# A change to a kernel

A Trainium2 kernel in raw Bass. Each change is traced through the code before it is run; then its result is given, and at the end why.

## The inputs

From the reference program:

~~~python
kernel_name = 'mk_adj_ffn_d2_adj_r2_1b211c'
~~~

The reference program's inputs, by name, type and shape:

~~~text
x: float32 [32, 256, 256]
adj: int32 [32, 256, 256]
L0_gnn_Wq: float32 [256, 256]
L0_gnn_bq: float32 [256]
L0_gnn_Wk: float32 [256, 256]
L0_gnn_bk: float32 [256]
L0_gnn_Wv: float32 [256, 256]
L0_gnn_bv: float32 [256]
L0_gnn_Wo: float32 [256, 256]
L0_gnn_bo: float32 [256]
L0_ffn_W_f: float32 [512, 256]
L0_ffn_b_f: float32 [256]
L0_ffn_W_i: float32 [512, 256]
L0_ffn_b_i: float32 [256]
L0_ffn_W_c: float32 [512, 256]
L0_ffn_b_c: float32 [256]
L0_ffn_W_o: float32 [512, 256]
L0_ffn_b_o: float32 [256]
L1_gnn_attn_w: float32 [3, 512]
L1_gnn_attn_b: float32 [3]
L1_gnn_W1: float32 [3, 256, 1024]
L1_gnn_b1: float32 [3, 1024]
L1_gnn_W2: float32 [3, 1024, 256]
L1_gnn_b2: float32 [3, 256]
L1_gnn_g1: float32 [3, 256]
L1_gnn_beta1: float32 [3, 256]
L1_gnn_g2: float32 [3, 256]
L1_gnn_beta2: float32 [3, 256]
L1_ffn_weight: float32 [256, 256]
~~~

## The kernel

This version passes the check below. Parts that the changes do not touch are left out, as marked.

~~~python
from contextlib import ExitStack
import concourse.bass as bass
from concourse import mybir
F32 = mybir.dt.float32
BF16 = mybir.dt.bfloat16
I32 = mybir.dt.int32
ALU = mybir.AluOpType
ACT = mybir.ActivationFunctionType
AX = mybir.AxisListType
P = 128
B, N, D = 32, 256, 256
NT = N // P
KC = D // P
H, HD = 8, 32
HG = P // HD
L = 3
FF = 4 * D
MC = FF // P
# ... lines 19 to 25 left out
def after(eng, sem, value):
    if isinstance(value, int) and value <= 0:
        return
    eng.wait_ge(sem, value)
def alone(eng, sem, value, passed):
    eng.wait_ge(sem, value)
    eng.sem_inc(passed, 1)
# ... lines 33 to 50 left out
def attention_phase(nc, t, a):
    with ExitStack() as ctx:
# ... lines 53 to 56 left out
        def sem(name):
            return ctx.enter_context(nc.semaphore("a_" + name))
# ... lines 59 to 78 left out
        weights_in, rows_in, bqs_done = sem("weights_in"), sem("rows_in"), sem("bqs_done")
        x_in, adj_in = sem("x_in"), sem("adj_in")
        selfadj_done, mask_done = sem("selfadj_done"), sem("mask_done")
        stats1_done, mv1_done, veps1_done, rstd1_done, xn_done = (
            sem(n) for n in ("stats1_done", "mv1_done", "veps1_done", "rstd1_done", "xn_done"))
        stats2_done, mv2_done, veps2_done, rstd2_done, xn2_done = (
            sem(n) for n in ("stats2_done", "mv2_done", "veps2_done", "rstd2_done", "xn2_done"))
        xnT_ps, xnT_done, xn2T_ps, xn2T_done = sem("xnT_ps"), sem("xnT_done"), sem("xn2T_ps"), sem("xn2T_done")
        q_ps, k_ps, v_ps = sem("q_ps"), sem("k_ps"), sem("v_ps")
        q_done, k_done, v_done = sem("q_done"), sem("k_done"), sem("v_done")
        scores_ps, max_done, probs_done = sem("scores_ps"), sem("max_done"), sem("probs_done")
        turned_ps, even_done, odd_done = sem("turned_ps"), sem("even_done"), sem("odd_done")
        heads_ps, rden_done, heads_done = sem("heads_ps"), sem("rden_done"), sem("heads_done")
        proj_ps, gated_done, x_done = sem("proj_ps"), sem("gated_done"), sem("x_done")
        passed = sem("passed")
        with nc.Block() as block:
            @block.sync
            def _(sp):
# ... lines 97 to 104 left out
                with nc.allow_non_contiguous_dma(reason="bias columns"):
                    sp.dma_start(bq_col[:, :], a["L0_gnn_bq"].rearrange("(c p) -> p c", p=P)).then_inc(rows_in, 16)
                    sp.dma_start(bk_col[:, :], a["L0_gnn_bk"].rearrange("(c p) -> p c", p=P)).then_inc(rows_in, 16)
                sp.dma_start(bv_row[:, :], a["L0_gnn_bv"].partition_broadcast(P)).then_inc(rows_in, 16)
                sp.dma_start(bo_row[:, :], a["L0_gnn_bo"].partition_broadcast(P)).then_inc(rows_in, 16)
                with sp.Fori(1, B) as b:
                    load(b)
            @block.gpsimd
            def _(pool):
                def rsqrt1(b):
                    pool.wait_ge(mv1_done, b + 1)
                    pool.tensor_tensor(veps1[:, :, 0], mv1[:, :, 1], t.eps[:, :], ALU.add).then_inc(veps1_done, 1)
                    pool.wait_ge(veps1_done, b + 1)
                    pool.tensor_tensor(rstd1[:, :, 0], veps1[:, :, 0], t.power[:, :], ALU.pow).then_inc(rstd1_done, 1)
                def rsqrt2(b):
                    pool.wait_ge(mv2_done, b + 1)
                    pool.tensor_tensor(veps2[:, :, 0], mv2[:, :, 1], t.eps[:, :], ALU.add).then_inc(veps2_done, 1)
                    pool.wait_ge(veps2_done, b + 1)
                    pool.tensor_tensor(rstd2[:, :, 0], veps2[:, :, 0], t.power[:, :], ALU.pow).then_inc(rstd2_done, 1)
                rsqrt1(0)
                with pool.Fori(0, B - 1) as b:
                    rsqrt1(b + 1)
# ... lines 127 to 129 left out
            def _(act):
# ... lines 131 to 171 left out
                with act.Fori(1, B - 1) as b:
# ... lines 173 to 175 left out
            def _(dve):
                def masks(b):
# ... lines 178 to 181 left out
                    for it in range(NT):
                        own, rest = slice(it * P, (it + 1) * P), slice((1 - it) * P, (2 - it) * P)
                        dve.tensor_tensor(selfadj[:, it, own], adj[:, it, own], t.ident[:, :], ALU.add)
# ... lines 185 to 198 left out
                def norm1(b):
                    dve.wait_ge(rstd1_done, b + 1)
                    after(dve, xnT_ps, b)
                    for it in range(NT):
                        last = dve.tensor_scalar(xn[:, it, :], t.x[:, b, it, :], mv1[:, it, 0:1], rstd1[:, it, :],
                                                 ALU.subtract, ALU.mult)
                    last.then_inc(xn_done, 1)
                def v_out(b):
                    dve.wait_ge(v_ps, b + 1)
                    for it in range(NT):
                        last = dve.tensor_tensor(v[:, it, :], v_bank[:, it * D:(it + 1) * D], bv_row[:, :], ALU.add)
                    last.then_inc(v_done, 1)
                def largest(b, h):
                    dve.wait_ge(scores_ps, b * H + h + 1)
                    dve.tensor_reduce(nmax[:, h, :], score_bank[h % 2][:, :].rearrange("p (t k) -> p t k", t=NT), AX.X,
                                      ALU.max, negate=True).then_inc(max_done, 1)
# ... lines 215 to 224 left out
                def residual(b):
                    dve.wait_ge(proj_ps, b + 1)
                    after(dve, xn2T_ps, b)
                    for it in range(NT):
                        last = dve.tensor_tensor(gated[:, it, :], head_bank[:, it * D:(it + 1) * D], bo_row[:, :], ALU.add)
                    last.then_inc(gated_done, 1)
                    dve.wait_ge(gated_done, b + 1)
                    dve.scalar_tensor_tensor(out=t.x[:, b, :, :], in0=gated[:, :, :], scalar=0.0, in1=t.x[:, b, :, :],
                                             op0=ALU.max, op1=ALU.add).then_inc(x_done, 1)
                    alone(dve, x_done, b + 1, passed)
                    for it in range(NT):
                        last = dve.bn_stats(stats2[:, it, :], t.x[:, b, it, :])
                    last.then_inc(stats2_done, 1)
                    alone(dve, stats2_done, b + 1, passed)
                    for it in range(NT):
                        last = dve.bn_aggr(mv2[:, it, :], stats2[:, it, :])
                    last.then_inc(mv2_done, 1)
                def norm2(b):
                    dve.wait_ge(rstd2_done, b + 1)
                    for it in range(NT):
                        last = dve.tensor_scalar(xn2[:, it, :], t.x[:, b, it, :], mv2[:, it, 0:1], rstd2[:, it, :],
                                                 ALU.subtract, ALU.mult)
                    last.then_inc(xn2_done, 1)
# ... lines 248 to 250 left out
                def graph(b, has_prev, has_next):
                    largest(b, 0)
                    largest(b, 1)
                    if has_prev:
                        norm2(b - 1)
                    largest(b, 2)
                    odd_out(b, 1)
                    largest(b, 3)
# ... lines 259 to 262 left out
                    largest(b, 4)
                    odd_out(b, 3)
                    largest(b, 5)
                    heads_out(b, 0)
                    if has_next:
                        norm1(b + 1)
                    largest(b, 6)
                    odd_out(b, 5)
                    largest(b, 7)
# ... lines 272 to 275 left out
                    residual(b)
# ... lines 277 to 279 left out
                norm1(0)
# ... lines 281 to 285 left out
                with dve.Fori(1, B - 1) as b:
                    graph(b, True, True)
                graph(B - 1, True, False)
                norm2(B - 1)
                xn2T_out(B - 1)
            @block.tensor
            def _(pe):
# ... lines 293 to 302 left out
                def turn_xn2(b):
                    pe.wait_ge(xn2_done, b + 1)
                    pe.wait_ge(k_done, min(b + 2, B) if isinstance(b, int) else b + 2)
# ... lines 306 to 322 left out
                def scores(b, h):
                    if h == 0:
                        pe.wait_ge(q_done, b + 1)
                        pe.wait_ge(k_done, b + 1)
                        pe.wait_ge(mask_done, b + 1)
                    after(pe, probs_done, b * H + h - 1)
                    o, c, bank = HD * (h % HG), h // HG, score_bank[h % 2]
                    pe.matmul(bank[:, :], t.identb[:, :], mask[:, :], start=True, stop=False, skip_group_check=True)
                    for it in range(NT):
                        last = pe.matmul(bank[:, it * N:(it + 1) * N], qT[o:o + HD, c, it * P:(it + 1) * P],
                                         kT[o:o + HD, c, :], start=False, stop=True, skip_group_check=True)
                    last.then_inc(scores_ps, 1)
                def turn_probs(b, h):
                    pe.wait_ge(probs_done, b * H + h + 1)
                    after(pe, odd_done if h % 2 else even_done, b * (H // 2) + h // 2)
                    for kt in range(NT):
                        for it in range(NT):
                            last = pe.transpose(turn_bank[h % 2][:, kt * N + it * P:kt * N + (it + 1) * P],
                                                probs[h % 2][:, it, kt * P:(kt + 1) * P], t.ident[:, :])
                    last.then_inc(turned_ps, 1)
# ... lines 343 to 366 left out
                def graph(b, has_prev, has_next):
                    scores(b, 0)
                    scores(b, 1)
                    turn_probs(b, 0)
                    scores(b, 2)
                    turn_probs(b, 1)
                    scores(b, 3)
                    if has_prev:
                        turn_xn2(b - 1)
                    turn_probs(b, 2)
                    scores(b, 4)
                    turn_probs(b, 3)
                    scores(b, 5)
                    weigh(b, 0)
                    turn_probs(b, 4)
                    scores(b, 6)
                    turn_probs(b, 5)
                    scores(b, 7)
                    if has_next:
                        turn_xn(b + 1)
                    turn_probs(b, 6)
                    turn_probs(b, 7)
# ... lines 389 to 399 left out
                with pe.Fori(1, B - 1) as b:
# ... lines 401 to 403 left out
def lstm_phase(nc, t, a, hidden):
    with ExitStack() as ctx:
        def sb(name, shape, dt=F32):
            return ctx.enter_context(nc.sbuf_tensor("l_" + name, shape, dt))
        def sem(name):
            return ctx.enter_context(nc.semaphore("l_" + name))
# ... lines 410 to 418 left out
        weights_in = sem("weights_in")
        xt_done, xt_free, hT_done = sem("xt_done"), sem("xt_free"), sem("hT_done")
        gates_ps, fi_done, cand_done, og_done, tanh_done = (
            sem(n) for n in ("gates_ps", "fi_done", "cand_done", "og_done", "tanh_done"))
        fresh_done, cell_done, h_done = sem("fresh_done"), sem("cell_done"), sem("h_done")
        stored = [sem("stored0"), sem("stored1")]
# ... lines 425 to 427 left out
        with nc.Block() as block:
            @block.sync
            def _(sp):
                for g, n in enumerate(names):
# ... lines 432 to 434 left out
                    for j in range(Q):
# ... lines 436 to 438 left out
                        sp.dma_start(bias[part, g, :], b[j * HQ:(j + 1) * HQ].partition_broadcast(B)).then_inc(weights_in, 16)
                with sp.Fori(0, N // STEPS) as s:
                    for half in range(2):
                        sp.wait_ge(h_done, s * STEPS + (half + 1) * SEG)
# ... lines 443 to 448 left out
            def _(pool):
                with pool.Fori(0, N // 2) as s:
# ... lines 451 to 454 left out
            def _(pe):
                def step(n, u):
# ... lines 457 to 465 left out
                    pe.wait_ge(hT_done, n + 1)
# ... lines 467 to 474 left out
                with pe.Fori(0, N // STEPS) as s:
# ... lines 476 to 478 left out
            def _(act):
# ... lines 480 to 487 left out
                with act.Fori(0, N // STEPS) as s:
# ... lines 489 to 491 left out
            def _(dve):
                def step(s, u):
# ... lines 494 to 500 left out
                    dve.tensor_tensor(cell[:, :], kept[:, :], fresh[:, :], ALU.add).then_inc(cell_done, 1)
# ... lines 502 to 505 left out
                    dve.tensor_tensor(hs[half][:, u % SEG, :], og[:, :], tanh_c[:, :], ALU.mult).then_inc(h_done, 1)
                    dve.wait_ge(h_done, n + 1)
                    dve.transpose(hT[:, :, :], hs[half][:, u % SEG, :]).then_inc(hT_done, 1)
                dve.memset(cell[:, :], 0.0).then_inc(cell_done, 1)
                dve.memset(hT[:, :, :], 0.0).then_inc(hT_done, 1)
                with dve.Fori(0, N // STEPS) as s:
                    for u in range(STEPS):
                        step(s, u)
def nodes_phase(nc, t, a, hidden):
    with ExitStack() as ctx:
        def sb(name, shape, dt=F32):
            return ctx.enter_context(nc.sbuf_tensor("n_" + name, shape, dt))
        def sem(name):
            return ctx.enter_context(nc.semaphore("n_" + name))
# ... lines 520 to 524 left out
        aw_in, product_done = sem("aw_in"), sem("product_done")
        hs_in, x_done, stats_done, mv_done, veps_done, rstd_done, norm_done = (
            [sem(f"{n}{i}") for i in range(2)]
            for n in ("hs_in", "x_done", "stats_done", "mv_done", "veps_done", "rstd_done", "norm_done"))
        passed = sem("passed")
        with nc.Block() as block:
            @block.sync
            def _(sp):
                sp.dma_start(aw[:, :, :], a["L1_gnn_attn_w"][0].rearrange("(s d) -> s d", s=2).partition_broadcast(P)
                             ).then_inc(aw_in, 16)
                with sp.Fori(0, B // 2) as g:
# ... lines 536 to 540 left out
            def _(pool):
                with pool.Fori(0, B // 2) as g:
                    for i in range(2):
                        b = g * 2 + i
                        pool.wait_ge(hs_in[i], g * 16 + 16)
                        pool.tensor_tensor(t.x[:, b, :, :], t.x[:, b, :, :], hs[i][:, :, :], ALU.add).then_inc(x_done[i], 1)
                    for i in range(2):
                        pool.wait_ge(mv_done[i], g + 1)
                        pool.tensor_tensor(veps[i][:, :, 0], mv[i][:, :, 1], t.eps[:, :], ALU.add).then_inc(veps_done[i], 1)
# ... lines 550 to 552 left out
            def _(dve):
                dve.wait_ge(aw_in, 16)
                with dve.Fori(0, B // 2) as g:
# ... lines 556 to 578 left out
def gnn_phase(nc, t, a):
    with ExitStack() as ctx:
# ... lines 581 to 584 left out
        def sem(name):
            return ctx.enter_context(nc.semaphore("g_" + name))
        w1, w2 = sb("w1", [P, KC, FF]), sb("w2", [P, MC, D])
        aw = sb("aw", [P, 2, D])
        g1_row, beta1_row, b2_row, g2_row, beta2_row = (
            sb(n, [P, D]) for n in ("g1_row", "beta1_row", "b2_row", "g2_row", "beta2_row"))
        g1_col, beta1_col, b1_col, ab_col = sb("g1_col", [P, KC]), sb("beta1_col", [P, KC]), sb("b1_col", [P, MC]), sb("ab_col", [P, 1])
        diag = sb("diag", [P, NT, P])
        own, top, lead = sb("own", [P, NT]), sb("top", [P, NT]), sb("lead", [P, NT])
        most, shift, shift2 = sb("most", [P, NT]), sb("shift", [P, NT]), sb("shift2", [P, NT])
        probs = sb("probs", [P, NT, N])
        total, rtotal = sb("total", [P, NT]), sb("rtotal", [P, NT])
        probsT = sb("probsT", [P, NT, N])
        r1, h, hT = sb("r1", [P, NT, D]), sb("h", [P, NT, D]), sb("hT", [P, KC, N])
        steep = r1
        act1 = sb("act1", [P, MC, N])
        r2 = sb("r2", [P, NT, D])
        product = sb("product", [P, D])
        stats1, mv1, veps1, rstd1 = (sb(n, [P, NT, w]) for n, w in (("stats1", 6), ("mv1", 2), ("veps1", 1), ("rstd1", 1)))
        stats2, mv2, veps2, rstd2 = (sb(n, [P, NT, w]) for n, w in (("stats2", 6), ("mv2", 2), ("veps2", 1), ("rstd2", 1)))
        score_bank, turn_bank, agg_bank, ff_bank = ps("S"), ps("T"), ps("A"), ps("F")
        hidden_bank = [ps(f"H{q}") for q in range(MC // 2)]
        NB = MC // 2
        att_in, ffn_in = sem("att_in"), sem("ffn_in")
        ATT_IN, FFN_IN = 6 * 16, 6 * 16
# ... lines 610 to 631 stand in the diff
            def _(sp):
                for l in range(L):
                    after(sp, h_done, l * B)
                    after(sp, hT_done, l * B)
                    row = lambda name, dst, done: sp.dma_start(dst[:, :], a[name][l].partition_broadcast(P)).then_inc(done, 16)
                    row("L1_gnn_g1", g1_row, att_in)
                    row("L1_gnn_beta1", beta1_row, att_in)
                    row("L1_gnn_b2", b2_row, att_in)
                    with nc.allow_non_contiguous_dma(reason="columns"):
                        sp.dma_start(g1_col[:, :], a["L1_gnn_g1"][l].rearrange("(c p) -> p c", p=P)).then_inc(att_in, 16)
                        sp.dma_start(beta1_col[:, :], a["L1_gnn_beta1"][l].rearrange("(c p) -> p c", p=P)).then_inc(att_in, 16)
                        sp.dma_start(ab_col[:, :], a["L1_gnn_attn_b"][l:l + 1].partition_broadcast(P)).then_inc(att_in, 16)
                    after(sp, ff_ps, l * B)
                    after(sp, nodes_done, l * B)
                    sp.wait_ge(pair_done, (l + 1) * B)
                    sp.dma_start(w1[:, :, :], a["L1_gnn_W1"][l].rearrange("(c p) n -> p c n", p=P)).then_inc(ffn_in, 16)
                    sp.dma_start(w2[:, :, :], a["L1_gnn_W2"][l].rearrange("(c p) n -> p c n", p=P)).then_inc(ffn_in, 16)
                    with nc.allow_non_contiguous_dma(reason="columns"):
                        sp.dma_start(b1_col[:, :], a["L1_gnn_b1"][l].rearrange("(c p) -> p c", p=P)).then_inc(ffn_in, 16)
                    row("L1_gnn_g2", g2_row, ffn_in)
                    row("L1_gnn_beta2", beta2_row, ffn_in)
                    sp.dma_start(aw[:, :, :], a["L1_gnn_attn_w"][min(l + 1, L - 1)].rearrange("(s d) -> s d", s=2
# ... lines 654 to 660 stand in the diff
                    pool.wait_ge(veps1_done, n + 1)
# ... lines 662 to 682 stand in the diff
                    pool.wait_ge(veps2_done, n + 1)
                    pool.tensor_tensor(rstd2[:, :, 0], veps2[:, :, 0], t.power[:, :], ALU.pow).then_inc(rstd2_done, 1)
                    pool.wait_ge(norm2_done, n + 1)
                    pool.wait_ge(ffn_in, (l + 1) * FFN_IN)
                    for it in range(NT):
                        last = pool.tensor_tensor(r2[:, it, :], r2[:, it, :], g2_row[:, :], ALU.mult)
                    last.then_inc(scaled_done, 1)
                    pool.wait_ge(scaled_done, n + 1)
# ... lines 691 to 704 stand in the diff
                    n = l * B + b
                    act.wait_ge(shift_done, n + 1)
                    after(act, turned_ps, n)
                    after(act, hT_ps, n)
                    after(act, h_done, n)
                    for it in range(NT):
                        act.activation(probs[:, it, :], score_bank[:, it * N:(it + 1) * N], ACT.Exp, bias=shift[:, it:it + 1])
                        last = act.activation(steep[:, it, :], score_bank[:, it * N:(it + 1) * N], ACT.Exp,
                                              bias=shift2[:, it:it + 1], scale=0.2)
                    last.then_inc(exp_done, 1)
                def feed(l, b):
                    n = l * B + b
                    act.wait_ge(ffn_in, (l + 1) * FFN_IN)
                    after(act, ff_ps, n)
                    for q in range(NB):
                        act.wait_ge(hidden_ps, n * NB + q + 1)
                        for i in range(2):
# ... lines 722 to 734 stand in the diff
                    after(dve, scores_ps, n)
                    for it in range(NT):
                        last = dve.tensor_scalar(diag[:, it, :], t.ident[:, :], pair[:, it, 1:2], None, ALU.mult)
# ... lines 738 to 743 stand in the diff
                    dve.wait_ge(top_done, n + 1)
                    dve.wait_ge(own_done, n + 1)
                    dve.tensor_tensor(lead[:, :], top[:, :], own[:, :], ALU.add).then_inc(lead_done, 1)
                    dve.wait_ge(lead_done, n + 1)
                    dve.scalar_tensor_tensor(out=most[:, :], in0=lead[:, :], scalar=0.2, in1=lead[:, :], op0=ALU.mult,
                                             op1=ALU.max).then_inc(most_done, 1)
                    dve.wait_ge(most_done, n + 1)
                    after(dve, exp_done, n)
# ... lines 752 to 757 stand in the diff
                                                        in1=steep[:, it, :], op0=ALU.mult, op1=ALU.max,
                                                        accum_out=total[:, it:it + 1])
# ... lines 760 to 768 stand in the diff
                    after(dve, h_done, n)
                    for it in range(NT):
                        last = dve.scalar_tensor_tensor(out=r1[:, it, :], in0=agg_bank[:, it * D:(it + 1) * D],
                                                        scalar=rtotal[:, it:it + 1], in1=t.nodes[:, b, it, :],
                                                        op0=ALU.mult, op1=ALU.add)
                    last.then_inc(r1_done, 1)
                    alone(dve, r1_done, n + 1, passed)
                    for it in range(NT):
                        last = dve.bn_stats(stats1[:, it, :], r1[:, it, :])
                    last.then_inc(stats1_done, 1)
# ... lines 779 to 782 left out
                    dve.wait_ge(rstd1_done, n + 1)
# ... lines 784 to 786 left out
                    last.then_inc(norm1_done, 1)
                    dve.wait_ge(hT_ps, n + 1)
                    after(dve, hidden_ps, n * NB)
                    for c in range(KC):
                        last = dve.tensor_scalar(hT[:, c, :], turn_bank[:, c * N:(c + 1) * N], g1_col[:, c:c + 1],
                                                 beta1_col[:, c:c + 1], ALU.mult, ALU.add)
                    last.then_inc(hT_done, 1)
                def feed(l, b):
                    n = l * B + b
                    dve.wait_ge(ff_ps, n + 1)
                    dve.wait_ge(h_done, n + 1)
                    after(dve, nodes_done, n)
                    dve.tensor_tensor(r2[:, :, :], ff_bank[:, :].rearrange("p (t d) -> p t d", t=NT), h[:, :, :],
                                      ALU.add).then_inc(r2_done, 1)
                    alone(dve, r2_done, n + 1, passed)
                    for it in range(NT):
                        last = dve.bn_stats(stats2[:, it, :], r2[:, it, :])
                    last.then_inc(stats2_done, 1)
                    alone(dve, stats2_done, n + 1, passed)
# ... lines 806 to 816 stand in the diff
                        it, s = k // 2, k % 2
                        dve.wait_ge(product_done, n * (2 * NT - 1) + k) if k < 2 * NT - 1 else dve.wait_ge(product_done, (n + 1) * (2 * NT - 1))
                        if k == 0:
                            dve.wait_ge(pair_done, B + n)
                        ins = dve.scalar_tensor_tensor(out=product[:, :], in0=t.nodes[:, b, it, :], scalar=1.0,
# ... lines 822 to 832 stand in the diff
                    n = l * B + b
                    pe.wait_ge(diag_done, n + 1)
                    after(pe, exp_done, n)
                    pe.matmul(score_bank[:, :], t.identb[:, :], t.gmask[:, b, :], start=True, stop=False,
                              skip_group_check=True)
                    for it in range(NT):
                        for jt in range(NT):
                            last = pe.matmul(score_bank[:, it * N + jt * P:it * N + (jt + 1) * P], t.ones[:, :],
                                             diag[:, jt, :], start=False, stop=True, skip_group_check=True)
                    last.then_inc(scores_ps, 1)
                def turn_probs(l, b):
                    n = l * B + b
                    pe.wait_ge(probs_done, n + 1)
                    after(pe, hT_done, n)
                    for jt in range(NT):
                        for it in range(NT):
                            last = pe.transpose(turn_bank[:, jt * N + it * P:jt * N + (it + 1) * P],
                                                probs[:, it, jt * P:(jt + 1) * P], t.ident[:, :])
                    last.then_inc(turned_ps, 1)
                def aggregate(l, b):
                    n = l * B + b
                    pe.wait_ge(turned_done, n + 1)
                    after(pe, r1_done, n)
                    for it in range(NT):
                        for jt in range(NT):
                            last = pe.matmul(agg_bank[:, it * D:(it + 1) * D], probsT[:, jt, it * P:(it + 1) * P],
                                             t.nodes[:, b, jt, :], start=(jt == 0), stop=(jt == NT - 1))
                    last.then_inc(agg_ps, 1)
                def turn_h(l, b):
                    n = l * B + b
                    pe.wait_ge(norm1_done, n + 1)
                    pe.wait_ge(turned_done, n + 1)
                    for c in range(KC):
                        for it in range(NT):
                            last = pe.transpose(turn_bank[:, c * N + it * P:c * N + (it + 1) * P],
                                                r1[:, it, c * P:(c + 1) * P], t.ident[:, :])
                    last.then_inc(hT_ps, 1)
                def up(l, b, banks):
                    n = l * B + b
                    if banks[0] == 0:
                        pe.wait_ge(hT_done, n + 1)
                        pe.wait_ge(ffn_in, (l + 1) * FFN_IN)
                        after(pe, gelu_done, n * NB)
                    for q in banks:
                        for i in range(2):
                            m = 2 * q + i
                            for c in range(KC):
                                last = pe.matmul(hidden_bank[q][:, i * N:(i + 1) * N], w1[:, c, m * P:(m + 1) * P],
                                                 hT[:, c, :], start=(c == 0), stop=(c == KC - 1))
                        last.then_inc(hidden_ps, 1)
                def down(l, b, banks):
                    n = l * B + b
                    if banks[0] == 0:
                        after(pe, r2_done, n)
                    for q in banks:
                        pe.wait_ge(gelu_done, n * NB + q + 1)
                        for i in range(2):
                            m = 2 * q + i
                            for it in range(NT):
                                last = pe.matmul(ff_bank[:, it * D:(it + 1) * D], act1[:, m, it * P:(it + 1) * P],
                                                 w2[:, m, :], start=(m == 0 and it == 0), stop=(m == MC - 1),
# ... lines 894 to 918 stand in the diff
    EXPONENT, HALF = 0x7F800000, 0x00400000
    U32 = mybir.dt.uint32
    with ExitStack() as ctx:
        def sb(name, shape, dt=F32):
            return ctx.enter_context(nc.sbuf_tensor("q_" + name, shape, dt))
        def sem(name):
            return ctx.enter_context(nc.semaphore("q_" + name))
        weight, wstep, wsum = (sb(n, [P, KC, D]) for n in ("weight", "wstep", "wsum"))
        wq = sb("wq", [P, KC, D], BF16)
        most, mosts, tops = sb("most", [P, 2]), sb("mosts", [P, B]), sb("tops", [P, 2])
# ... lines 929 to 937 left out
        weight_in, most_done, tops_done, math_done, wq_done, wchain = (
            sem(n) for n in ("weight_in", "most_done", "tops_done", "math_done", "wq_done", "wchain"))
        (x_done, stats_done, mv_done, veps_done, rstd_done, norm_done, scaled_done, val_done, power_done, step_done,
         sum_done, xq_done, turned_ps, turned_done, out_ps, res_done, stored) = ([sem(f"{n}{i}") for i in range(2)] for n in (
# ... lines 942 to 944 left out
        passed = sem("passed")
        with nc.Block() as block:
            @block.sync
            def _(sp):
                sp.dma_start(weight[:, :, :], a["L1_ffn_weight"].rearrange("(c p) n -> p c n", p=P)).then_inc(weight_in, 16)
                with sp.Fori(0, G) as g:
# ... lines 951 to 956 left out
            def _(pool):
                with pool.Fori(0, G) as g:
                    for i in range(2):
                        b = g * 2 + i
                        pool.tensor_tensor(t.x[:, b, :, :], t.x[:, b, :, :], t.nodes[:, b, :, :], ALU.add).then_inc(x_done[i], 1)
                    for i in range(2):
                        pool.wait_ge(mv_done[i], g + 1)
                        pool.tensor_tensor(veps[i][:, :, 0], mv[i][:, :, 1], t.eps[:, :], ALU.add).then_inc(veps_done[i], 1)
# ... lines 965 to 968 left out
                with pool.Fori(0, G) as g:
                    for i in range(2):
                        pool.wait_ge(step_done[i], g + 1)
                        pool.tensor_tensor(total[i][:, :, :], val[i][:, :, :], step_of[i][:, :, :], ALU.add).then_inc(sum_done[i], 1)
# ... lines 973 to 976 left out
            def _(act):
                with act.Fori(0, G) as g:
# ... lines 979 to 983 left out
            def _(pe):
                pe.wait_ge(wq_done, 1)
                with pe.Fori(0, G) as g:
# ... lines 987 to 1002 left out
            def _(dve):
                with dve.Fori(0, G) as g:
# ... lines 1005 to 1048 left out
                dve.tensor_tensor(wsum[:, :, :], weight[:, :, :], wstep[:, :, :], ALU.add).then_inc(wchain, 1)
# ... lines 1050 to 1064 left out
                def result(g, i):
                    dve.wait_ge(out_ps[i], g + 1)
                    dve.wait_ge(stored[i], g * 16)
                    dve.scalar_tensor_tensor(out=res[i][:, :, :], in0=out_bank[i][:, :].rearrange("p (t d) -> p t d", t=NT),
                                             scalar=oscale[:, 0:1], in1=t.x[:, g * 2 + i, :, :], op0=ALU.mult,
                                             op1=ALU.add).then_inc(res_done[i], 1)
                with dve.Fori(0, G) as g:
# ... lines 1072 to 1096 left out
_INS = ['x', 'adj', 'L0_gnn_Wq', 'L0_gnn_bq', 'L0_gnn_Wk', 'L0_gnn_bk', 'L0_gnn_Wv', 'L0_gnn_bv', 'L0_gnn_Wo',
        'L0_gnn_bo', 'L0_ffn_W_f', 'L0_ffn_b_f', 'L0_ffn_W_i', 'L0_ffn_b_i', 'L0_ffn_W_c', 'L0_ffn_b_c',
        'L0_ffn_W_o', 'L0_ffn_b_o', 'L1_gnn_attn_w', 'L1_gnn_attn_b', 'L1_gnn_W1', 'L1_gnn_b1', 'L1_gnn_W2',
        'L1_gnn_b2', 'L1_gnn_g1', 'L1_gnn_beta1', 'L1_gnn_g2', 'L1_gnn_beta2', 'L1_ffn_weight']
# ... lines 1101 to 1115 left out
~~~

## The check

Each version is built for the chip and then run in the instruction-level simulator with its race detector on. The run must end, and the outputs must be finite and agree with the reference within bounds. A version can fail by a data race, a semaphore race, a deadlock, NaN or inf, wrong values, a read of memory that it has not written, or a refusal by the build. The simulator fills memory that was never written with NaN and refuses most reads of bytes that still belong to an earlier tile.

## Change 1, to the kernel above

~~~diff
--- before.py
+++ after.py
@@ -610,22 +610,26 @@
         pair_done, nodes_done = sem("pair_done"), sem("nodes_done")
         (diag_done, scores_ps, own_done, top_done, lead_done, most_done, shift_done, exp_done, probs_done,
          rtotal_done, turned_ps, turned_done, agg_ps, r1_done, stats1_done, mv1_done, veps1_done, rstd1_done,
-         norm1_done, hg_done, hb_done, h_done, hT_ps, hT_done, hidden_ps, gelu_done, ff_ps, r2_done, stats2_done,
+         norm1_done, hg_done, h_done, hT_ps, hT_done, hidden_ps, gelu_done, ff_ps, r2_done, stats2_done,
          mv2_done, veps2_done, rstd2_done, norm2_done, scaled_done, product_done) = (sem(n) for n in (
             "diag_done", "scores_ps", "own_done", "top_done", "lead_done", "most_done", "shift_done", "exp_done",
             "probs_done", "rtotal_done", "turned_ps", "turned_done", "agg_ps", "r1_done", "stats1_done", "mv1_done",
-            "veps1_done", "rstd1_done", "norm1_done", "hg_done", "hb_done", "h_done", "hT_ps", "hT_done",
+            "veps1_done", "rstd1_done", "norm1_done", "hg_done", "h_done", "hT_ps", "hT_done",
             "hidden_ps", "gelu_done", "ff_ps", "r2_done", "stats2_done", "mv2_done", "veps2_done", "rstd2_done",
             "norm2_done", "scaled_done", "product_done"))
-        def walk(eng, attend, both, feed):
-            attend(0, 0)
+        rows_done = sem("rows_done")
+        def walk(eng, start, body, end):
+            start((0, 0))
+            body((0, 1), (0, 0), None)
             with eng.Fori(0, L - 1) as l:
-                with eng.Fori(0, B - 1) as b:
-                    both(l, b, l, b + 1)
-                both(l, B - 1, l + 1, 0)
-            with eng.Fori(0, B - 1) as b:
-                both(L - 1, b, L - 1, b + 1)
-            feed(L - 1, B - 1)
+                with eng.Fori(1, B - 1) as b:
+                    body((l, b + 1), (l, b), (l, b - 1))
+                body((l + 1, 0), (l, B - 1), (l, B - 2))
+                body((l + 1, 1), (l + 1, 0), (l, B - 1))
+            with eng.Fori(1, B - 1) as b:
+                body((L - 1, b + 1), (L - 1, b), (L - 1, b - 1))
+            body(None, (L - 1, B - 1), (L - 1, B - 2))
+            end((L - 1, B - 1))
         passed = sem("passed")
         with nc.Block() as block:
             @block.sync
@@ -654,7 +658,7 @@
                                  ).partition_broadcast(P)).then_inc(ffn_in, 16)
             @block.gpsimd
             def _(pool):
-                def attend(l, b):
+                def rsqrt1(l, b):
                     n = l * B + b
                     pool.wait_ge(mv1_done, n + 1)
                     pool.tensor_tensor(veps1[:, :, 0], mv1[:, :, 1], t.eps[:, :], ALU.add).then_inc(veps1_done, 1)
@@ -662,21 +666,20 @@
                     pool.tensor_tensor(rstd1[:, :, 0], veps1[:, :, 0], t.power[:, :], ALU.pow).then_inc(rstd1_done, 1)
                 def residual(l, b):
                     n = l * B + b
+                    if isinstance(b, int) and b == 0:
+                        pool.wait_ge(att_in, (l + 1) * ATT_IN)
+                        pool.tensor_tensor(beta1_row[:, :], beta1_row[:, :], b2_row[:, :], ALU.add).then_inc(rows_done, 1)
                     pool.wait_ge(norm1_done, n + 1)
-                    pool.wait_ge(att_in, (l + 1) * ATT_IN)
                     after(pool, r2_done, n)
                     for it in range(NT):
                         last = pool.tensor_tensor(h[:, it, :], r1[:, it, :], g1_row[:, :], ALU.mult)
                     last.then_inc(hg_done, 1)
                     pool.wait_ge(hg_done, n + 1)
+                    pool.wait_ge(rows_done, l + 1)
                     for it in range(NT):
                         last = pool.tensor_tensor(h[:, it, :], h[:, it, :], beta1_row[:, :], ALU.add)
-                    last.then_inc(hb_done, 1)
-                    pool.wait_ge(hb_done, n + 1)
-                    for it in range(NT):
-                        last = pool.tensor_tensor(h[:, it, :], h[:, it, :], b2_row[:, :], ALU.add)
                     last.then_inc(h_done, 1)
-                def feed(l, b):
+                def finish(l, b):
                     n = l * B + b
                     pool.wait_ge(mv2_done, n + 1)
                     pool.tensor_tensor(veps2[:, :, 0], mv2[:, :, 1], t.eps[:, :], ALU.add).then_inc(veps2_done, 1)
@@ -691,14 +694,13 @@
                     for it in range(NT):
                         last = pool.tensor_tensor(t.nodes[:, b, it, :], r2[:, it, :], beta2_row[:, :], ALU.add)
                     last.then_inc(nodes_done, 1)
-                def first(l, b):
-                    attend(l, b)
-                    residual(l, b)
-                def both(l, b, l1, b1):
-                    attend(l1, b1)
-                    residual(l1, b1)
-                    feed(l, b)
-                walk(pool, first, both, feed)
+                def body(ahead, now, behind):
+                    residual(*now)
+                    if behind:
+                        finish(*behind)
+                    if ahead:
+                        rsqrt1(*ahead)
+                walk(pool, lambda at: rsqrt1(*at), body, lambda at: finish(*at))
             @block.scalar
             def _(act):
                 def attend(l, b):
@@ -722,13 +724,14 @@
                             last = act.activation(act1[:, 2 * q + i, :], hidden_bank[q][:, i * N:(i + 1) * N], ACT.Gelu,
                                                   bias=b1_col[:, 2 * q + i:2 * q + i + 1])
                         last.then_inc(gelu_done, 1)
-                def both(l, b, l1, b1):
-                    attend(l1, b1)
-                    feed(l, b)
-                walk(act, attend, both, feed)
+                def body(ahead, now, behind):
+                    if ahead:
+                        attend(*ahead)
+                    feed(*now)
+                walk(act, lambda at: attend(*at), body, lambda at: None)
             @block.vector
             def _(dve):
-                def attend(l, b):
+                def as_neighbour(l, b):
                     n = l * B + b
                     pair = t.pair[:, b, :, :]
                     dve.wait_ge(pair_done, n + 1)
@@ -738,6 +741,8 @@
                     last.then_inc(diag_done, 1)
                     dve.wait_ge(att_in, (l + 1) * ATT_IN)
                     dve.tensor_scalar(own[:, :], pair[:, :, 0], ab_col[:, 0:1], None, ALU.add).then_inc(own_done, 1)
+                def largest(l, b):
+                    n = l * B + b
                     dve.wait_ge(scores_ps, n + 1)
                     dve.tensor_reduce(top[:, :], score_bank[:, :].rearrange("p (t k) -> p t k", t=NT), AX.X,
                                       ALU.max).then_inc(top_done, 1)
@@ -752,6 +757,8 @@
                     dve.tensor_tensor(shift[:, :], own[:, :], most[:, :], ALU.subtract)
                     dve.scalar_tensor_tensor(out=shift2[:, :], in0=own[:, :], scalar=0.2, in1=most[:, :], op0=ALU.mult,
                                              op1=ALU.subtract).then_inc(shift_done, 1)
+                def larger(l, b):
+                    n = l * B + b
                     dve.wait_ge(exp_done, n + 1)
                     for it in range(NT):
                         last = dve.scalar_tensor_tensor(out=probs[:, it, :], in0=probs[:, it, :], scalar=1.0,
@@ -760,9 +767,13 @@
                     last.then_inc(probs_done, 1)
                     dve.wait_ge(probs_done, n + 1)
                     dve.reciprocal(rtotal[:, :], total[:, :]).then_inc(rtotal_done, 1)
+                def turned(l, b):
+                    n = l * B + b
                     dve.wait_ge(turned_ps, n + 1)
                     after(dve, agg_ps, n)
                     dve.tensor_copy(probsT[:, :, :], turn_bank[:, :]).then_inc(turned_done, 1)
+                def norm1(l, b):
+                    n = l * B + b
                     dve.wait_ge(agg_ps, n + 1)
                     dve.wait_ge(rtotal_done, n + 1)
                     after(dve, hT_ps, n)
@@ -806,11 +817,15 @@
                     for it in range(NT):
                         last = dve.bn_aggr(mv2[:, it, :], stats2[:, it, :])
                     last.then_inc(mv2_done, 1)
+                def norm2(l, b):
+                    n = l * B + b
                     dve.wait_ge(rstd2_done, n + 1)
                     for it in range(NT):
                         last = dve.tensor_scalar(r2[:, it, :], r2[:, it, :], mv2[:, it, 0:1], rstd2[:, it, :],
                                                  ALU.subtract, ALU.mult)
                     last.then_inc(norm2_done, 1)
+                def next_pair(l, b):
+                    n = l * B + b
                     dve.wait_ge(nodes_done, n + 1)
                     dve.wait_ge(ffn_in, (l + 1) * FFN_IN)
                     for k in range(2 * NT):
@@ -822,11 +837,31 @@
                                                        in1=aw[:, s, :], op0=ALU.mult, op1=ALU.mult,
                                                        accum_out=t.pair[:, b, it, s:s + 1])
                         ins.then_inc(product_done if k < 2 * NT - 1 else pair_done, 1)
-                def both(l, b, l1, b1):
-                    attend(l1, b1)
-                    feed(l, b)
+                def start(at):
+                    as_neighbour(*at)
+                    largest(*at)
+                    larger(*at)
+                    turned(*at)
+                    norm1(*at)
+                def body(ahead, now, behind):
+                    if ahead:
+                        as_neighbour(*ahead)
+                        largest(*ahead)
+                    if behind:
+                        norm2(*behind)
+                    if ahead:
+                        larger(*ahead)
+                    if behind:
+                        next_pair(*behind)
+                    if ahead:
+                        turned(*ahead)
+                        norm1(*ahead)
+                    feed(*now)
+                def end(at):
+                    norm2(*at)
+                    next_pair(*at)
                 dve.sem_inc(pair_done, B)
-                walk(dve, attend, both, feed)
+                walk(dve, start, body, end)
             @block.tensor
             def _(pe):
                 def scores(l, b):
@@ -894,25 +929,26 @@
                                                  skip_group_check=True)
                         if q == NB - 1:
                             last.then_inc(ff_ps, 1)
-                def attend(l, b):
-                    scores(l, b)
-                    turn_probs(l, b)
-                    aggregate(l, b)
-                    turn_h(l, b)
-                def feed(l, b):
-                    up(l, b, range(NB))
-                    down(l, b, range(NB))
-                def both(l, b, l1, b1):
-                    up(l, b, [0])
-                    scores(l1, b1)
-                    up(l, b, [1, 2, 3])
-                    turn_probs(l1, b1)
-                    down(l, b, [0])
-                    aggregate(l1, b1)
-                    down(l, b, [1, 2])
-                    turn_h(l1, b1)
-                    down(l, b, [3])
-                walk(pe, attend, both, feed)
+                def start(at):
+                    scores(*at)
+                    turn_probs(*at)
+                    aggregate(*at)
+                    turn_h(*at)
+                def body(ahead, now, behind):
+                    up(*now, [0])
+                    if ahead:
+                        scores(*ahead)
+                    up(*now, [1, 2, 3])
+                    if ahead:
+                        turn_probs(*ahead)
+                    down(*now, [0])
+                    if ahead:
+                        aggregate(*ahead)
+                    down(*now, [1, 2])
+                    if ahead:
+                        turn_h(*ahead)
+                    down(*now, [3])
+                walk(pe, start, body, lambda at: None)
 def last_phase(nc, t, a, out):
     STEP = float(2 ** 20)
     LEAST = 1.5 * 2 ** 14
~~~

### Trace

1. The diff, hunk by hunk.
   - Semaphores and `walk`: `hb_done` goes and `rows_done` comes. `walk` now passes up to three graphs (`ahead`, `now`, `behind`), so the tail of a graph runs one body later.
   - Pool: `attend` becomes `rsqrt1`. At constant `b == 0`, `beta1_row += b2_row`; the separate `b2_row` add over `h` goes. `feed` becomes `finish`, run for `behind`.
   - Scalar: `attend(ahead)` then `feed(now)`.
   - Vector: `attend` is cut into `as_neighbour`, `largest`, `larger`, `turned`, `norm1`. `feed` is cut into `feed`, `norm2`, `next_pair`, the last two run for `behind`.
   - Tensor: the interleave is kept, with `ahead` optional.

2. Coverage of `walk`, B = 32, L = 3. `start` takes (0,0); the first body has now (0,0). For l = 0 the loop has now (0,1)..(0,30), then now (0,31), then now (1,0). The next trip gives (1,1)..(1,31) and (2,0); the tail gives (2,1)..(2,30), (2,31), and `end` takes (2,31). Each graph is ahead once, now once and behind once, in rising order. No count is skipped.

3. Pool rows. Can `beta1_row` be summed twice, or before its load? The branch `isinstance(b, int) and b == 0` is met with now (0,0) and (l+1,0), both with a literal 0, three times in all. It waits `att_in` at 96, 192, 288. The sum increments `rows_done`, and `pool.wait_ge(rows_done, l + 1)` stands before the add into `h`, so that read of `beta1_row` is ordered after its write. The reload for the next layer waits `h_done` at l*B, after every reader. The sum (r1·g1 + (beta1 + b2)) differs only in rounding. The `hT` path uses `beta1_col`, which is unchanged. Closed.

4. `h` and `r2` in the steady state, now n = 5. `residual` has `after(pool, r2_done, 5)`, so `feed` of graph 4 has read `h`. `feed` of graph 5 has `after(dve, nodes_done, 5)`, so `finish` of graph 4 has read `r2` before it is overwritten. `stats2` and `mv2` of graph 5 are written after `norm2` of graph 4 in the same queue, and `norm2` waits for `rstd2_done`, which follows the Pool read of `mv2`. Those orders hold.

5. `steep = r1`, ahead n = 6. Does the Exp write land on an `r1` still being read? `after(act, hT_ps, 6)` and `after(act, h_done, 6)` wait for graph 5's transposes and Pool's `residual` of graph 5. `residual` comes first in Pool's body and needs only `norm1_done` 6 and `r2_done` 5, both from the preceding body. Closed, and no cycle there.

6. Steady-state progress. Tensor `up(now, [0])` needs `hT_done` n+1, given by the previous Vector body. `scores(ahead)` needs `diag_done`, which Vector gives in `as_neighbour`. `largest` then completes, followed by `norm2(behind)`, `larger`, `next_pair(behind)`, whose `nodes_done` comes from `finish(behind)`. Pool has it before `rsqrt1(ahead)`, while `norm1(ahead)` follows on Vector. Layer 0 advances.

7. Layer edge, body now (0,31), ahead (1,0), behind (0,30). `as_neighbour(1,0)` waits `att_in` 192. Sync issues those loads after `h_done` 32 and `hT_done` 32. `norm1(0,31)` ran in the body before, so both counts can arrive. Tensor's `up(0,31)` needs `ffn_in` 96, long met, and then `scores(1,0)` makes `scores_ps` 33. At the end of this Vector body `feed(0,31)` gives `r2_done` 32. `norm2(0,31)` and `next_pair(0,31)` have not run; `nodes_done` reaches 31 and `pair_done` reaches 32 + 31 = 63.

8. Next body: now (1,0), ahead (1,1), behind (0,31). Who loads the layer 1 weights? Sync with l = 1 meets `after(sp, nodes_done, l * B)`, that is 32, and `sp.wait_ge(pair_done, (l + 1) * B)`, that is 64, before `w1` and the rest. Both need graph (0,31) to be finished by Pool and by `next_pair`.

9. Tensor in this body starts with `up(*now, [0])`. As `banks[0] == 0`, it runs `pe.wait_ge(ffn_in, (l + 1) * FFN_IN)` with l = 1, that is 192. Only after it comes `scores(1,1)`, which would bring `scores_ps` to 34. Could the count of 192 be met without step 8's loads? Layer 0 gives six increments of 16, 96 in all, and the other 96 stand after Sync's waits. No.

10. Vector in this body: `as_neighbour(1,1)` passes (`pair_done` at least 34, `scores_ps` at least 33, `att_in` 192). Then `largest(1,1)` runs `dve.wait_ge(scores_ps, n + 1)` with n = 33, that is 34. The count is 33. `norm2(0,31)` and `next_pair(0,31)` stand behind that wait in the Vector program.

11. Can Pool give `nodes_done` 32 by itself? `finish(0,31)` can make `rstd2`, but `pool.wait_ge(norm2_done, n + 1)` needs 32, and it is 31 because `norm2(0,31)` is unreached. So the ring is closed: Tensor waits for `ffn_in` 192, Sync for `nodes_done` 32, Pool for `norm2_done` 32, Vector for `scores_ps` 34, and that belongs to Tensor's later `scores(1,1)`. Scalar is no way out: `attend(1,1)` waits for `shift_done` 34, which follows `largest`.

12. Was this ring open before the change? The old `both(l, B-1, l+1, 0)` ran the whole old `feed(0,31)` on Vector, with norm2 and the pair products, before `attend(1,1)`. So `pair_done` 64 came before anything that needed `up(1,0)`. The deferral by one body creates the cycle.

13. Weighing. The data orders examined in layer 0 hold, and the row sum is guarded. The ring at the start of layer 1 depends on fixed program order and exact counts, not on timing, so every schedule meets it. The forecast is a hang with five engines stopped after layer 0, before any output is written.

Verdict before the run: it deadlocks (chance of passing: 3 in 100).

### Result

The version deadlocked.

~~~text
DeadlockException: Deadlock detected!
simulate(): machine quiescent with 6 timeline(s) still parked — deadlock:
  Core 0: DVE waits for PE, PE waits for SP, SP waits for PL, PL waits for DVE.
  The program has branches, so an instruction said to be still to come may never run.
  Core 0: DVE is stuck at I-3227 (TensorReduce, kernel.py:747): g_scores_ps (Sem178) is 33 and must be >= 34. PE I-3647 (Matmult, kernel.py:875) adds 1 on each pass of its loop, and PE is stuck in that loop at I-3815; 3 more instructions would add to it.
  Core 0: PE is stuck at I-3815 (RegisterAlu, just before kernel.py:915): g_ffn_in (Sem174) is 96 and must be >= 192. SP I-2340 (DMACopy, kernel.py:651) would add 16, but comes 1 instruction after I-2339, where SP is stuck; 11 more instructions would add to it.
  Core 0: SP is stuck at I-2339 (EventSemaphore, just before kernel.py:651): g_nodes_done (Sem176) is 31 and must be >= 32. PL I-2432 (TensorTensor, kernel.py:695) adds 1 on each pass of its loop, and PL is stuck in that loop at I-2507; 5 more instructions would add to it.
  Core 0: PL is stuck at I-2507 (EventSemaphore, just before kernel.py:691): g_norm2_done (Sem208) is 31 and must be >= 32. DVE I-2995 (TensorScalarPtr, kernel.py:824) adds 1 on each pass of its loop, and DVE is stuck in that loop at I-3227; 5 more instructions would add to it.
  ... the rest is left out
~~~

## Trying a fix

Steps 9 to 11 found this ring: DVE lacks g_scores_ps 34, PE g_ffn_in 192, SP g_nodes_done 32, PL g_norm2_done 32. At this edge `scores(*ahead)` must precede `up(*now, [0])`; reordering Tensor leaves the Vector and Pool deferral intact.

~~~diff
--- before.py
+++ after.py
@@ -936,6 +936,9 @@
                     turn_h(*at)
                 def body(ahead, now, behind):
+                    edge = bool(behind) and isinstance(now[1], int) and now[1] == 0
+                    if edge:
+                        scores(*ahead)
                     up(*now, [0])
-                    if ahead:
+                    if ahead and not edge:
                         scores(*ahead)
                     up(*now, [1, 2, 3])
~~~

At both layer edges `scores(1,1)` or its layer 2 twin needs only `diag_done` and the previous `exp_done`. Then `largest`, `norm2`, `larger` and `next_pair` can run, Sync loads the weights, and `up` follows. The Exp needs nothing from that `up`, and the score bank keeps its own guards. The remaining risk is a later race or wait that the hang hid, in left-out lines or after layer 0; the printed counts show none. Chance of passing: 88 in 100.

The patched version passed the check.

The pass confirms that `scores(*ahead)` first at the layer edges opens the ring; the patched version was not run on a chip. The patch cures the fault, since it removes the wait ring itself. It gives up starting `up(*now, [0])` ahead of those scores at the two edges. Running `norm2` and `next_pair` before `largest` there, in Vector's `body`, is another place to mend (not run): neither waits for anything behind that `up`. So the "must precede" before the run is too strong.

## Why change 1 failed

The rule comes from the code's counts: a wait cannot be met if its increments stand behind waits that need it. Before the change, Vector's `feed(l, B-1)` held both the norm and the pair products, and ran before `attend(l+1, 1)`, so the loads for the next layer needed nothing that Tensor issues from that layer's first `up` on.

A chip would likely hang too (not run): the Trainium skill's page on debugging hangs lists unsatisfiable semaphore waits as a cause.

The trace in hindsight. The cause was reached, by steps 8 to 11, step 10 being decisive.

Step 13 is false in "stopped after layer 0": `nodes_done` is 31 of 32, so graph (0,31) of layer 0 is unfinished.

The `pair_done` value of 63 recounts from the code as 32 + 31; the printed message does not show it. The counts in the message settle that the first layer's steady state advances, as step 6 says. The trace named no second fault, and the pass of the patched version shows none behind the ring.

To carry over. When a change defers the tail of an item by one loop body, check at each layer edge whether a load that waits for that tail is needed earlier in the same body by an engine whose later output the tail's queue waits for ahead of the tail.
